# A change to a kernel

A Trainium2 kernel in raw Bass. Each change is traced through the code before it is run; then its result is given, and at the end why.

## The inputs

From the reference program:

~~~python
kernel_name = 'mk_gnn_preln_d2_gnn_r8_6f7f41'
~~~

The reference program's inputs, by name, type and shape:

~~~text
x: float32 [6250, 96]
src: int32 [106250]
dst: int32 [106250]
edge_attr_4: float32 [106250, 4]
edge_weight: float32 [106250]
L0_gnn_W_node: float32 [96, 96]
L0_gnn_b_node: float32 [96]
L0_gnn_g_node: float32 [96]
L0_gnn_beta_node: float32 [96]
L0_gnn_W_edge: float32 [4, 96]
L0_gnn_b_edge: float32 [96]
L0_gnn_g_edge: float32 [96]
L0_gnn_beta_edge: float32 [96]
L0_gnn_W_msg: float32 [288, 96]
L0_gnn_b_msg: float32 [96]
L0_gnn_g_msg: float32 [96]
L0_gnn_beta_msg: float32 [96]
L1_gnn_W1: float32 [96, 96]
L1_gnn_b1: float32 [96]
L1_gnn_W2: float32 [96, 96]
L1_gnn_b2: float32 [96]
~~~

## The kernel

This version passes the check below. Parts that the changes do not touch are left out, as marked.

~~~python
import numpy as np
import concourse.bass as bass
from concourse import mybir
ALU = mybir.AluOpType
ACT = mybir.ActivationFunctionType
AX = mybir.AxisListType
F32 = mybir.dt.float32
BF16 = mybir.dt.bfloat16
I32 = mybir.dt.int32
ds = bass.ds
N, D, E, DE = 6250, 96, 106250, 4
EPS = 1e-5
P = 128
TQ, QC, RC = 4, 4, 4
QE = TQ * P
NCH = -(-E // (QE * QC * RC)) * RC
NQ = NCH * QC
NT = NQ * TQ
EP = NT * P
NIT = NCH // RC
GC = RC - 1
QR = QC * RC
TR = QR * TQ
CT = QC * TQ
LASTV = E - (NQ - 1) * QE
QB = NQ // 2
NCOL = NT + TR
W = 64
# ... lines 29 to 31 left out
NB, NPART = 50, 125
HB = 5
NIB = NB // (2 * HB)
HALVES = ((0, 3), (3, HB))
# ... lines 36 to 38 left out
CREDIT = QR
def nth(n):
    return n + 1 + CREDIT
class Kernel:
    pass
def allocate(nc, k):
# ... lines 45 to 52 left out
    k.xs = sb("xs", [NPART, NB, D])
    k.nfT = sb("nfT", [P, N])
    k.aggT = sb("aggT", [P, NPAD])
    k.tables = sb("tables", [NPART, NB, 2, D])
    k.gathered = sb("gathered", [P, TR, D])
    k.src_cols = sb("src_cols", [P, NCOL], I32)
    k.src_stage = sb("src_stage", [P, TR], I32)
# ... lines 60 to 69 left out
    k.w_node = sb("w_node", [P, D])
# ... lines 71 to 77 left out
    k.b_gcn = sb("b_gcn", [NPART, 2, D])
    k.b_msg_row = sb("b_msg_row", [P, D])
    k.sq_sum = sb("sq_sum", [1, D])
    k.dinv = sb("dinv", [NPART, NB])
    k.rstd = sb("rstd", [NPART, NB])
    k.shift = sb("shift", [NPART, NB])
    k.stats = sb("stats", [NPART, NB, 6])
    k.small = sb("small", [NPART, 4, NB])
    k.deg = sb("deg", [NPART, 3, NB])
    k.edge_stats = sb("edge_stats", [D, NQ, 6])
    k.node_stats = sb("node_stats", [D, 2 * NIB * 2, 6])
# ... lines 89 to 92 left out
    ring = k.gathered[:, :, :].rearrange("p t d -> p (t d)")
    hT_at = TR * D - 2 * HB * NPART
    k.hT = ring[:, hT_at:].rearrange("p (a b c) -> p a b c", a=2, b=HB)
    k.h = ring[0:NPART, hT_at - 2 * HB * D:hT_at].rearrange("p (a b c) -> p a b c", a=2, b=HB)
# ... lines 97 to 108 left out
    k.estack = view([2, QC * QE], BF16, KS)
    k.edgeT = view([2, QE])
    passes_at = at[0]
    k.drow = view([2, QC * QE], BF16)
    k.p2w = view([2 * QC, 2 * D], BF16)
# ... lines 114 to 120 left out
    k.p2_room = view([2, NB // XL * NS * D], BF16, NPART)
    at[0] = 0
    k.sumT = view([2, HB, NPART])
    k.nodeT = view([2, HB, NPART])
    k.mix_room = view([2, HB, D], parts=NPART)
    k.bank = [nc.alloc_psum_tensor(f"bank{i}", [P, 512], F32) for i in range(8)]
    k.gather_tab = nc.dram_tensor("gather_tab", [N, D], F32).ap()
    k.stash_tab = nc.dram_tensor("stash_tab", [P, NIT, CT * D], F32).ap()
# ... lines 129 to 137 left out
def named(nc, k, *names):
    for n in names:
        if n not in k.sems:
            k.sems[n] = nc.alloc_semaphore(n)
    return [k.sems[n] for n in names]
def linker(eng, sem):
    n = [0]
    def link(ins):
        n[0] += 1
        ins.then_inc(sem, 1)
        eng.wait_ge(sem, n[0])
    return link
COLUMNS = ("L0_gnn_b_node", "L0_gnn_g_node", "L0_gnn_beta_node", "L0_gnn_b_edge", "L0_gnn_g_edge",
           "L0_gnn_beta_edge", "L0_gnn_g_msg", "L0_gnn_beta_msg")
def col(k, name):
    i = COLUMNS.index(name)
    return k.cols[:, i:i + 1]
# ... lines 155 to 162 left out
def move_windows(nc, k, move):
    sems = named(nc, k, "move_link", "move_clipped", "move_stored")
    link_sem, clipped, stored = sems
    with nc.Block() as block:
        @block.vector
        def _(dve):
            link = linker(dve, link_sem)
            link(dve.tensor_scalar(k.rel_rows[:, :, :], k.rel_rows[:, :, :], float(-move), None, ALU.add))
            link(dve.tensor_scalar(k.rel_cols[:, :, :], k.rel_cols[:, :, :], float(-move), None, ALU.add))
            link(dve.tensor_scalar(k.base_all[:, :], k.base_all[:, :], float(move), None, ALU.add))
# ... lines 173 to 179 left out
def affine(dve, link, k, o, what):
    c = k.aff
    link(dve.reciprocal(c[:, o + 3:o + 4], c[:, o + 2:o + 3]))
    link(dve.tensor_tensor(c[:, o + 4:o + 5], c[:, o + 3:o + 4], col(k, f"L0_gnn_g_{what}"), ALU.mult))
    link(dve.tensor_tensor(c[:, o + 5:o + 6], c[:, o:o + 1], c[:, o + 4:o + 5], ALU.mult))
    link(dve.tensor_tensor(c[:, o + 5:o + 6], col(k, f"L0_gnn_beta_{what}"), c[:, o + 5:o + 6], ALU.subtract))
def layernorm_sums(dve, link, k):
    st = k.stats[:, :, :]
    m0, m1, v0, v1 = st[:, :, 1], st[:, :, 4], st[:, :, 2], st[:, :, 5]
    mean, half, var = k.small[:, 0, :], k.small[:, 1, :], k.small[:, 2, :]
    dve.tensor_tensor(mean, m0, m1, ALU.add)
    dve.tensor_tensor(var, v0, v1, ALU.add)
    link(dve.tensor_tensor(half, m0, m1, ALU.subtract))
    link(dve.scalar_tensor_tensor(half, half, 0.25, half, ALU.mult, ALU.mult))
    link(dve.scalar_tensor_tensor(var, var, 1.0 / D, half, ALU.mult, ALU.add))
# ... lines 195 to 197 left out
def tile_of(t, n):
    return t[:, ds(n, 1), :].rearrange("p a d -> p (a d)")
def half_turns(eng, step):
    with eng.Fori(0, NIB - 1) as it:
        for half in range(2):
            step(it * 2 + half, half, True)
    for half in range(2):
        step((NIB - 1) * 2 + half, half, False)
def normal_rows(act, k, g, half, turned, h_done):
    act.wait_ge(turned, nth(g - 2))
    for t in range(HB):
        n = g * HB + t
        ins = act.activation(k.h[:, half, t, :], tile_of(k.xs, n), ACT.Relu,
                             bias=k.shift[:, ds(n, 1)], scale=k.rstd[:, ds(n, 1)])
    ins.then_inc(h_done, 1)
def turn_rows(pe, k, bank, g, half, h_done, hT_done, turned):
    pe.wait_ge(h_done, nth(g))
    pe.wait_ge(hT_done, nth(g - 1))
    for i, (lo, hi) in enumerate(HALVES):
        for t in range(lo, hi):
            ins = pe.transpose(k.bank[bank + i][0:D, (t - lo) * NPART:(t - lo + 1) * NPART], k.h[:, half, t, :],
                               k.ident[0:NPART, 0:NPART])
    ins.then_inc(turned, 1)
def columns_out(dve, k, bank, g, half, turned, products_done, hT_done):
    dve.wait_ge(turned, nth(g))
    dve.wait_ge(products_done, nth(g - 2))
    for i, (lo, hi) in enumerate(HALVES):
        ins = dve.tensor_copy(k.hT[0:D, half, lo:hi, :].rearrange("p t n -> p (t n)"),
                              k.bank[bank + i][0:D, 0:(hi - lo) * NPART])
    ins.then_inc(hT_done, 1)
def tile_of_turn(x, g, t):
    return x[:, :, :].rearrange("p (g t) d -> p g t d", t=HB)[:, ds(g, 1), t, :].rearrange("p a d -> p (a d)")
XL = 5
SB = 4
def first_phase(nc, k, a, ring):
# ... lines 233 to 239 stand in the diff
    sems = named(nc, k, *names)
# ... lines 241 to 247 stand in the diff
    p2_stored = (p2_stored0, p2_stored1)
    x_landed = named(nc, k, *[f"x_landed{i}" for i in range(XL)])
    landed, tab_stored = (rows_landed_a, rows_landed_b), (tab_stored0, tab_stored1)
    message = MessagePass(nc, k, ring)
    stash_landed, k.stash_saved = ({c: nc.alloc_semaphore(f"stash_{name}{c}") for c in range(1, RC)}
                                   for name in ("landed", "saved"))
    NI, CI = NCH // 2, 2
    QI = CI * QC
    FW = DE * EP // P
    room = k.gathered[:, :, :].rearrange("p t d -> p (t d)")
    dst_q = room[0:QB, 0:2 * QE].bitcast(I32).rearrange("p (b e) -> p b e", b=2)
    spans = room[0:QB, 2 * QE:4 * QE].rearrange("p (b e) -> p b e", b=2)
    dst_p = room[:, 4 * QE:4 * QE + NT].bitcast(I32)
    weight_p = room[:, 4 * QE + NT:4 * QE + 2 * NT]
    span_row = k.bank[5][0:1, 0:QB]
# ... lines 263 to 265 left out
    with nc.Block() as block:
        @block.sync
        def _(sp):
# ... lines 269 to 278 left out
            early = [(k.w12[0:D, 0:D], wm[0:D, :]), (k.w12[0:D, D:2 * D], wm[D:2 * D, :]),
                     (k.w_node[0:D, :], a["L0_gnn_W_node"])]
            early += [(k.cols[:, i:i + 1], a[name].unsqueeze(1)) for i, name in enumerate(COLUMNS)]
            for dst, src in early:
                sp.dma_start(dst, src).then_inc(early_landed, 16)
            sp.dma_start(k.src_cols[:, :], a["src"]).then_inc(src_landed, 16)
# ... lines 285 to 293 left out
            late += [(k.b_gcn[:, i, :], a[name].unsqueeze(0).broadcast_to([NPART, D]))
                     for i, name in enumerate(("L1_gnn_b1", "L1_gnn_b2"))]
            for dst, src in late:
                sp.dma_start(dst, src).then_inc(weights_landed, 16)
            for i in range(NS):
                sp.wait_ge(edge_part, i + 1)
# ... lines 300 to 304 left out
            with sp.Fori(0, NIB) as it:
                for half in range(2):
                    g = it * 2 + half
                    sp.wait_ge(copied, nth(g))
                    sp.dma_start(tab[:, ds(g * HB, HB), :], k.tables[:, ds(g * HB, HB), 0, :])\
# ... lines 310 to 317 left out
            with sp.Fori(0, NI) as it:
                for c in range(CI):
                    sp.wait_ge(edge_mm, nth(it * QI + (c - 2) * QC + QC - 1))
# ... lines 321 to 325 left out
            message.sync(sp)
        @block.gpsimd
        def _(pool):
            link = linker(pool, pool_link)
            for t in (k.w12, k.w_node, k.w3, k.w3e):
# ... lines 331 to 343 left out
            for r in range(P // W):
                link(pool.iota(k.node_of_row[r * W:(r + 1) * W, :], [[0, 1]], 0, 1, allow_small_or_imprecise_dtypes=True))
            for t in (k.ones[:, :],):
                link(pool.memset(t, 1.0))
            for t in (k.sq_sum[:, :], k.aff_lhs[:, :, :], k.aff_node[:, :], k.nfT[D:P, :]):
                link(pool.memset(t, 0.0))
            link(pool.memset(k.nfT[D:D + 1, :], 1.0))
            link(pool.memset(k.aggT[:, :], 0.0))
            pool.sem_inc(sums_cleared, 1)
            for i in range(NS - 1):
                pool.wait_ge(edge_part, i + 1)
                pool.tensor_tensor(k.w_edge[:, :], k.w_edge[:, :], k.w_edge_parts[:, i, :], ALU.subtract)\
                    .then_inc(edge_rest, 1)
                pool.tensor_tensor(k.edge_raw, k.edge_raw, k.edge_parts[:, i, :], ALU.subtract).then_inc(edge_rest, 1)
            pool.wait_ge(edge_rest, 2 * (NS - 1))
            edge_parts(k, pool.tensor_copy, NS - 1).then_inc(edge_part, 1)
# ... lines 360 to 366 stand in the diff
                    .then_inc(message.staged, 1)
            pool.wait_ge(message.staged, GC)
            message.gpsimd(pool)
        @block.tensor
        def _(pe):
            for s in (turned, w12_done, products_done):
                pe.sem_inc(s, CREDIT)
            pe.wait_ge(consts_ready, 1)
            pe.wait_ge(span_ready, 1)
# ... lines 376 to 382 stand in the diff
                pe.wait_ge(hT_done, nth(g))
                pe.wait_ge(copied, nth(g - 1))
                for t in range(HB):
# ... lines 386 to 401 stand in the diff
                    n = it * QI + q
                    if q % QC == 0:
                        pe.wait_ge(landed[q // QC], it * 16 + 16)
                    pe.wait_ge(edge_act, nth(n - SB))
                    pe.matmul(k.bank[q % SB][0:D, :], k.w_edge_stack[:, :],
                              k.estack[:, q // QC, (q % QC) * QE:(q % QC + 1) * QE], start=True, stop=True)\
                      .then_inc(edge_mm, 1)
            pe.wait_ge(shift_ready, 1)
            pe.matmul(k.bank[2][:, 0:D], k.aff_lhs[:, 0, :], k.w3[0:D, :], start=True, stop=True).then_inc(shift_done, 1)
            pe.wait_ge(w3e_ready, 1)
            pe.wait_ge(flag_done, 1)
            pe.wait_ge(nf_done, nth(2 * NIB - 1))
            message.tensor(pe)
        @block.scalar
        def _(act):
            for s in (h_done, copied):
                act.sem_inc(s, CREDIT)
            act.wait_ge(edge_landed, 32)
            edge_parts(k, act.copy, 0).then_inc(edge_part, 1)
            act.wait_ge(var_ready, 1)
            act.wait_ge(consts_ready, 1)
            act.activation(k.small[:, 3, :], k.small[:, 2, :], ACT.Sqrt, bias=k.eps[0:NPART, :]).then_inc(root_done, 1)
            act.wait_ge(norm_ready, 1)
            def copy_out(g, half, more):
                if more:
                    normal_rows(act, k, g + 2, half, turned, h_done)
                act.wait_ge(w12_done, nth(g))
                for b in range(-(-HB // 2)):
                    tiles = min(2, HB - 2 * b)
                    ins = act.copy(k.tables[:, ds(g * HB + 2 * b, tiles), :, :].rearrange("p a s d -> p (a s d)"),
                                   k.bank[2 + b][0:NPART, 0:tiles * 2 * D])
                ins.then_inc(copied, 1)
            for half in range(2):
                normal_rows(act, k, half, half, turned, h_done)
            half_turns(act, copy_out)
            act.wait_ge(copied, nth(2 * NIB - 1))
            act.wait_ge(parts_stored, 16 * NS)
            for i in range(XL):
                if i >= 2:
                    act.wait_ge(p2_stored[i % 2], 16 * (i // 2))
                for s, at in enumerate((0, 2, 1)):
# ... lines 443 to 446 left out
            act.sem_inc(edge_act, CREDIT)
            with act.Fori(0, NI) as it:
                for q in range(QI):
# ... lines 450 to 452 left out
                    act.activation(edge_buffer(k, q), k.bank[q % SB][0:D, :], ACT.Relu,
                                   bias=col(k, "L0_gnn_b_edge")).then_inc(edge_act, 1)
# ... lines 455 to 457 left out
            message.scalar(act)
        @block.vector
        def _(dve):
            link = linker(dve, dve_link)
            message.credit(dve)
            dve.memset(k.hT[D:P, :, :, :], 0.0).then_inc(hT_done, CREDIT)
            dve.wait_ge(dst_landed, 48)
            link(dve.tensor_copy(k.rel_rows[:, :, :], dst_q))
            link(dve.tensor_reduce(k.base_q[:, :], k.rel_rows[:, :, :], AX.X, ALU.min))
            dve.sem_inc(base_ready, 1)
            link(dve.tensor_tensor(k.rel_rows[:, :, :], k.rel_rows[:, :, :],
                                   k.base_q[:, :].unsqueeze(2).broadcast_to([QB, 2, QE]), ALU.subtract))
            link(dve.scalar_tensor_tensor(spans, k.rel_rows[:, :, :], FAR / 2, k.rel_rows[:, :, :], ALU.is_lt, ALU.mult))
            link(dve.tensor_reduce(k.span[:, 0:1], spans, AX.XY, ALU.max))
            dve.sem_inc(span_ready, 1)
            for b in range(NB):
                if b % XB == 0:
                    dve.wait_ge(x_landed[b // XB], 16)
                ins = dve.bn_stats(k.stats[:, b, :], k.xs[:, b, :])
            link(ins)
            layernorm_sums(dve, link, k)
            dve.sem_inc(var_ready, 1)
# ... lines 480 to 505 stand in the diff
                    dve.wait_ge(p2_part, NS * i + s + 1)
                    dve.tensor_tensor(rest, rest, p2_piece(k, i % 2)[:, :, at, :], ALU.subtract).then_inc(p2_rest, 1)
            dve.wait_ge(base_back, 16)
            dve.wait_ge(cols_ready, 2)
            link(dve.tensor_tensor(k.rel_cols[:, :, :], k.rel_cols[:, :, :],
                                   k.base_all[:, :].unsqueeze(2).broadcast_to([P, NQ, TQ]), ALU.subtract))
            clip_windows(dve, link, k, clipped)
            dve.wait_ge(span_turned, 1)
            link(dve.tensor_reduce(k.span[0:1, 1:2], span_row, AX.X, ALU.max))
            link(dve.tensor_scalar(k.flag[:, :], k.span[0:1, 1:2], float(W), None, ALU.is_ge))
            dve.sem_inc(flag_done, 1)
            dve.wait_ge(parts_stored, 16 * NS)
            link(dve.memset(k.edgeT[D:P, :, :], 0.0))
            link(dve.memset(k.edgeT[D:D + 1, :, :], 1.0))
            dve.sem_inc(edge_stat, CREDIT)
            with dve.Fori(0, NI) as it:
                for q in range(QI):
                    n = it * QI + q
                    dve.wait_ge(edge_act, nth(n))
                    dve.bn_stats(tile_of(k.edge_stats, n), edge_buffer(k, q)).then_inc(edge_stat, 1)
            dve.wait_ge(edge_stat, nth(NQ - 1))
            link(dve.bn_stats(k.edge_stats[:, NQ - 1, :], edge_buffer(k, NQ - 1)[:, 0:LASTV]))
# ... lines 528 to 532 left out
            dve.wait_ge(sums_cleared, 1)
# ... lines 534 to 538 left out
            link(dve.tensor_tensor(k.w3e[D:D + 1, :], k.bank[2][D:D + 1, 0:D], k.b_msg_row[D:D + 1, :], ALU.add))
            dve.sem_inc(w3e_ready, 1)
            message.vector(dve)
    end_phase(nc, sems + x_landed + message.sems)
def load_stack(sp, k, room, chunk):
    return sp.dma_start(k.estack[:, room, :], k.edge_tab[:, ds(chunk * QC * QE, QC * QE)].unsqueeze(0)
                        .broadcast_to([NS, NS * DE, QC * QE]))
# ... lines 546 to 552 left out
def gather_tiles(pool, k, c, landed):
    for t in range(c * CT, (c + 1) * CT):
        pool.indirect_dma_start(k.gathered[:, t, :], None, k.gather_tab,
                                bass.IndirectOffsetOnAxis(ap=k.src_stage[:, t:t + 1], axis=0)).then_inc(landed[c], 16)
def stash_place(n):
    return 1 + (n - NIT) % GC
def stash_uses(c):
    return sum(stash_place(n) == c for n in range(NIT))
def stash_rows(pool, k, landed, saved, staged, turns):
    def gather(n, i):
        c = stash_place(i)
        pool.tensor_copy(k.src_stage[:, c * CT:(c + 1) * CT], k.src_cols[:, ds(n * TR, CT)]).then_inc(staged, 1)
        pool.wait_ge(staged, n + 1)
        pool.sem_inc(turns, 1)
        gather_tiles(pool, k, c, landed)
    def save(n, i, times):
        c = stash_place(i)
        pool.wait_ge(landed[c], times * (16 * CT))
        pool.sem_inc(turns, 1)
        pool.dma_start(k.stash_tab[:, ds(n, 1), :].rearrange("p a w -> p (a w)"),
                       k.gathered[:, c * CT:(c + 1) * CT, :].rearrange("p t d -> p (t d)")).then_inc(saved[c], 16)
    for i in range(GC):
        gather(i, i)
        if i >= 1:
            save(i - 1, i - 1, 1)
    with pool.Fori(1, NIT // GC) as it:
        for i in range(GC):
            pool.wait_ge(saved[stash_place(i)], it * 16)
            pool.sem_inc(turns, 1)
            gather(it * GC + i, i)
            save(it * GC + i - 1, (i - 1) % GC, it + 1 if i else it)
    for n in range(NIT - NIT % GC, NIT):
        pool.wait_ge(saved[stash_place(n)], n // GC * 16)
        gather(n, n)
        save(n - 1, n - 1, (n - 1) // GC + 1)
    save(NIT - 1, NIT - 1, (NIT - 1) // GC + 1)
    for c in range(1, RC):
        pool.wait_ge(saved[c], stash_uses(c) * 16)
def gather_rows(pool, k, ring, staged, used, turns, first):
    with pool.Fori(0, NIT) as it:
        for c in range(first, RC):
            pool.wait_ge(staged, it * (RC - first) + c - first + 1)
            pool.wait_ge(used, nth(it * QR + c * QC + QC - 1 - QR))
            pool.sem_inc(turns, 1)
            gather_tiles(pool, k, c, ring)
    for c in range(first, RC):
        pool.wait_ge(ring[c], NIT * 16 * CT)
def stage_first(act, k, staged, first):
    for c in range(first, RC):
        act.copy(k.src_stage[:, c * CT:(c + 1) * CT], k.src_cols[:, c * CT:(c + 1) * CT]).then_inc(staged, 1)
def stage_next(act, k, it, c, ring, staged):
    act.wait_ge(ring[c], it * (16 * CT) + 16 * CT)
    act.copy(k.src_stage[:, c * CT:(c + 1) * CT], k.src_cols[:, ds((it + 1) * TR + c * CT, CT)]).then_inc(staged, 1)
def window_base(eng, k, n):
    return eng.value_load(k.base_int[0:1, ds(n, 1)], min_val=0, max_val=N)
def turns_of_quads(eng, step):
    with eng.Fori(0, NIT - 1) as it:
        step(it, False)
    step(NIT - 1, True)
class MessagePass:
    def __init__(self, nc, k, ring):
        self.k, self.ring = k, ring
        self.sems = named(nc, k, "staged", "turns", "add_done", "edge_product", "edge_relu",
                          "onehotT_done", "onehot_done", "pre_done", "relu_done", "square_done", "seg_done", "sum_done",
                 "rows_landed0", "rows_landed1", "est_landed0", "est_landed1", "p2_landed0", "p2_landed1",
                          "reloaded")
        (self.staged, self.turns, self.add_done, self.edge_product, self.edge_relu, self.onehotT_done,
         self.onehot_done, self.pre_done, self.relu_done, self.square_done, self.seg_done, self.sum_done) = self.sems[0:12]
        self.rows_landed, self.est_landed, self.p2_landed = self.sems[12:14], self.sems[14:16], self.sems[16:18]
        self.reloaded = self.sems[18]
    def gpsimd(self, pool):
        gather_rows(pool, self.k, self.ring, self.staged, self.add_done, self.turns, 1)
    def sync(self, sp):
        k, ring = self.k, self.ring
        with sp.Fori(0, NIT) as it:
            for c in range(RC):
                last = it * QR + (c - 2) * QC + QC - 1
                i = it * RC + c
                sp.wait_ge(self.edge_product, nth(last))
                load_stack(sp, k, c % 2, i).then_inc(self.est_landed[c % 2], 16)
                sp.wait_ge(self.onehotT_done, nth(last))
                sp.dma_start(k.drow[:, c % 2, :], k.rel_tab[ds(i * QC, QC), :].rearrange("q e -> (q e)")
                             .unsqueeze(0).broadcast_to([P, QC * QE])).then_inc(self.rows_landed[c % 2], 16)
                if c == 0:
                    sp.wait_ge(k.stash_saved[stash_place(0)], 16)
                    sp.wait_ge(self.add_done, nth(it * QR + QC - 1 - QR))
                    sp.dma_start(k.gathered[:, 0:CT, :].rearrange("p t d -> p (t d)"),
                                 k.stash_tab[:, ds(it, 1), :].rearrange("p a w -> p (a w)")).then_inc(self.reloaded, 16)
                if c == 1:
                    for s in range(1, RC):
                        sp.wait_ge(k.stash_saved[s], stash_uses(s) * 16)
                bases = [window_base(sp, k, it * QR + c * QC + q) for q in range(QC)]
                sp.wait_ge(self.pre_done, nth(last))
                for q in range(QC):
                    slot = (c % 2) * QC + q
                    sp.dma_start(k.p2w[0:W, slot, :], k.p2_tab[ds(bases[q], W), 0:2 * D]).then_inc(self.p2_landed[c % 2], 16)
                    sp.dma_start(k.p2w[W:P, slot, 0:D], k.p2_tab[ds(bases[q], W), 2 * D:3 * D])\
                      .then_inc(self.p2_landed[c % 2], 16)
    def tensor(self, pe):
        k, ring = self.k, self.ring
        for s in (self.edge_product, self.pre_done, self.seg_done):
            pe.sem_inc(s, CREDIT)
        def edge(it, q):
            it, q = it + q // QR, q % QR
            if q % QC == 0:
                pe.wait_ge(self.est_landed[q // QC % 2], it * (16 * RC // 2) + 16 * (q // QC // 2 + 1))
            pe.wait_ge(self.edge_relu, nth(it * QR + q - 2))
            pe.matmul(k.bank[q % 2][0:D, :], k.w_edge_stack[:, :],
                      k.estack[:, q // QC % 2, (q % QC) * QE:(q % QC + 1) * QE], start=True, stop=True)\
              .then_inc(self.edge_product, 1)
        def message(it, q):
            it, q = it + q // QR, q % QR
            n = it * QR + q
            c = q // QC
            if q % QC == 0:
                pe.wait_ge(self.p2_landed[c % 2], it * (32 * QC * RC // 2) + 32 * QC * (c // 2 + 1))
            pe.wait_ge(self.edge_relu, nth(n))
            pe.wait_ge(self.onehotT_done, nth(n))
            pe.wait_ge(self.add_done, nth(n - 2))
            slot = (c % 2) * QC + q % QC
            for j in range(TQ):
                out = k.bank[2 + q % 2][:, j * D:(j + 1) * D]
# ... lines 675 to 677 left out
                ins = pe.matmul(out, k.edgeT[:, q % 2, e], k.w3e[:, :], start=False, stop=True)
            ins.then_inc(self.pre_done, 1)
        def sums(it, q):
            n = it * QR + q
# ... lines 682 to 684 left out
            for j in range(TQ):
                pe.matmul(k.bank[4 + q % 2][0:D + 2, 0:W], k.msg[:, q % 2, j, 0:D + 2], k.onehot[:, q % 2, j, :],
                          start=(j == 0), stop=(j == TQ - 1))
            for j in range(TQ):
                ins = pe.matmul(k.bank[6 + q % 2][0:1, 0:D], k.msg[:, q % 2, j, D:D + 1],
                                k.msg_sq[:, q % 2, j, :], start=(j == 0), stop=(j == TQ - 1))
            ins.then_inc(self.seg_done, 1)
        def turn(it, last):
            for q in range(1, QR if last else QR + 1):
                if not last or q + 1 < QR:
                    edge(it, q + 1)
                message(it, q)
                sums(it, q - 1)
            if last:
                sums(it, QR - 1)
        edge(0, 0)
        edge(0, 1)
        message(0, 0)
        turns_of_quads(pe, turn)
    def stage_first(self, act):
        stage_first(act, self.k, self.staged, 1)
    def scalar(self, act):
        k, ring = self.k, self.ring
        for s in (self.edge_relu, self.relu_done, self.square_done):
            act.sem_inc(s, CREDIT)
        def edge(it, q):
            it, q = it + q // QR, q % QR
            n = it * QR + q
            act.wait_ge(self.edge_product, nth(n))
            act.wait_ge(self.pre_done, nth(n - 2))
            act.activation(k.edgeT[0:D, q % 2, :], k.bank[q % 2][0:D, :], ACT.Relu,
                           bias=col(k, "L0_gnn_b_edge")).then_inc(self.edge_relu, 1)
        def turn(it, last):
            for q in range(QR):
                n = it * QR + q
                if not last or q + 1 < QR:
                    edge(it, q + 1)
                if q % QC == 0 and q // QC >= 1:
                    stage_next(act, k, it, q // QC, ring, self.staged)
                act.wait_ge(self.add_done, nth(n))
# ... lines 725 to 731 left out
    def credit(self, dve):
        for s in (self.add_done, self.onehotT_done, self.onehot_done, self.sum_done):
            dve.sem_inc(s, CREDIT)
    def vector(self, dve):
        k, ring = self.k, self.ring
        def targets_by_node(it, q):
            it, q = it + q // QR, q % QR
            n = it * QR + q
            c = q // QC
            if q % QC == 0:
                dve.wait_ge(self.rows_landed[c % 2], it * (16 * RC // 2) + 16 * (c // 2 + 1))
            dve.wait_ge(self.pre_done, nth(n - 2))
            dve.tensor_scalar(k.onehotT[:, q % 2, :], k.drow[:, c % 2, (q % QC) * QE:(q % QC + 1) * QE],
                              k.node_of_row[:, :], None, ALU.is_equal).then_inc(self.onehotT_done, 1)
        def targets_by_edge(it, q):
            it, q = it + q // QR, q % QR
            n = it * QR + q
            dve.wait_ge(self.seg_done, nth(n - 2))
            dve.tensor_copy(k.msg[:, q % 2, :, D:D + 2], k.edge_cols[:, ds(n * TQ, TQ), :])
            dve.tensor_tensor(k.onehot[:, q % 2, :, :], k.iota[:, :].unsqueeze(1).broadcast_to([P, TQ, W]),
                              k.rel_cols[:, ds(n, 1), :].rearrange("p a j -> p (a j)").unsqueeze(2)
                              .broadcast_to([P, TQ, W]), ALU.is_equal).then_inc(self.onehot_done, 1)
        def add_sums(it, q):
            n = it * QR + q
# ... lines 756 to 758 left out
            window = k.aggT[0:D + 2, ds(base, W)]
            dve.tensor_tensor(window, window, k.bank[4 + q % 2][0:D + 2, 0:W], ALU.add)
            dve.tensor_tensor(k.sq_sum[:, :], k.sq_sum[:, :], k.bank[6 + q % 2][0:1, 0:D], ALU.add)\
               .then_inc(self.sum_done, 1)
        def add_rows(it, q):
            it, q = it + q // QR, q % QR
            n = it * QR + q
            if q == 0:
                dve.wait_ge(self.reloaded, it * 16 + 16)
            elif q % QC == 0:
                dve.wait_ge(ring[q // QC], it * (16 * CT) + 16 * CT)
            dve.wait_ge(self.pre_done, nth(n))
            dve.wait_ge(self.relu_done, nth(n - 2))
            dve.tensor_tensor(k.pre[:, q % 2, :, :], k.gathered[:, q * TQ:(q + 1) * TQ, :],
                              k.bank[2 + q % 2][:, 0:TQ * D].rearrange("p (j d) -> p j d", j=TQ), ALU.add)\
               .then_inc(self.add_done, 1)
        def turn(it, last):
            for q in range(1, QR if last else QR + 1):
                if not last or q + 1 < QR:
                    targets_by_node(it, q + 1)
                add_rows(it, q)
                if not last or q + 1 < QR:
                    targets_by_edge(it, q + 1)
                add_sums(it, q - 1)
            if last:
                add_sums(it, QR - 1)
# ... lines 785 to 790 left out
def message_pass(nc, k, ring):
    message = MessagePass(nc, k, ring)
    with nc.Block() as block:
        @block.gpsimd
        def _(pool):
            message.gpsimd(pool)
        @block.sync
        def _(sp):
            message.sync(sp)
        @block.tensor
        def _(pe):
            message.tensor(pe)
        @block.scalar
        def _(act):
            message.stage_first(act)
            message.scalar(act)
        @block.vector
        def _(dve):
            message.credit(dve)
            message.vector(dve)
    end_phase(nc, message.sems)
def gcn_pass(nc, k, ring, layer=None):
    sems = named(nc, k, "staged", "turns", "onehot_done", "seg_done", "sum_done",
                 "pick_done", "own_link")
    staged, turns, onehot_done, seg_done, sum_done, pick_done, own_link = sems
    with nc.Block() as block:
        @block.gpsimd
        def _(pool):
            gather_rows(pool, k, ring, staged, seg_done, turns, 0)
        @block.scalar
        def _(act):
            stage_first(act, k, staged, 0)
            with act.Fori(0, NIT) as it:
                for c in range(RC):
                    stage_next(act, k, it, c, ring, staged)
        @block.tensor
        def _(pe):
            pe.sem_inc(seg_done, CREDIT)
            with pe.Fori(0, NIT) as it:
                for q in range(QR):
                    n = it * QR + q
                    if q % QC == 0:
                        pe.wait_ge(ring[q // QC], it * (16 * CT) + 16 * CT)
                    pe.wait_ge(onehot_done, nth(n))
                    pe.wait_ge(sum_done, nth(n - 2))
                    for j in range(TQ):
                        ins = pe.matmul(k.bank[q % 2][0:D, 0:W], k.gathered[:, q * TQ + j, :], k.onehot[:, q % 2, j, :],
                                        start=(j == 0), stop=(j == TQ - 1))
                    ins.then_inc(seg_done, 1)
        @block.vector
        def _(dve):
            for s in (sum_done, onehot_done, pick_done):
                dve.sem_inc(s, CREDIT)
            if layer is not None:
                link = linker(dve, own_link)
                own = k.tables[:, :, 0, :]
                link(dve.tensor_tensor(own, own, k.dinv[:, :].unsqueeze(2).broadcast_to([NPART, NB, D]), ALU.mult))
                link(dve.tensor_tensor(own, own, k.b_gcn[:, layer, :].unsqueeze(1).broadcast_to([NPART, NB, D]), ALU.add))
            def weights(it, q):
                n = it * QR + q
                dve.wait_ge(seg_done, nth(n - 2))
                hot = k.onehot[:, q % 2, :, :]
                dve.tensor_tensor(hot, k.iota[:, :].unsqueeze(1).broadcast_to([P, TQ, W]),
                                  k.rel_cols[:, ds(n, 1), :].rearrange("p a j -> p (a j)").unsqueeze(2)
                                  .broadcast_to([P, TQ, W]), ALU.is_equal).then_inc(pick_done, 1)
                dve.wait_ge(pick_done, nth(n))
                dve.tensor_tensor(hot, hot, k.edge_cols[:, ds(n * TQ, TQ), 1:2].broadcast_to([P, TQ, W]), ALU.mult)\
                   .then_inc(onehot_done, 1)
            def add_sums(it, q):
# ... lines 860 to 864 left out
                dve.tensor_tensor(window, window, k.bank[q % 2][0:D, 0:W], ALU.add).then_inc(sum_done, 1)
# ... lines 866 to 886 left out
def copy_sums(act, k, g, half, read, copied):
    by_tile = k.aggT[:, 0:N].rearrange("k (p b) -> k b p", b=NB)
    act.wait_ge(read, nth(g - 2))
    act.copy(k.sumT[:, half, :, :], by_tile[:, ds(g * HB, HB), :]).then_inc(copied, 1)
def clear_sums(pool, k, copied, cleared):
    pool.wait_ge(copied, nth(2 * NIB - 1))
    pool.memset(k.aggT[0:D, :], 0.0).then_inc(cleared, 1)
    pool.wait_ge(cleared, 1)
def between_phase(nc, k):
# ... lines 896 to 901 left out
    with nc.Block() as block:
# ... lines 903 to 906 left out
        def _(pe):
# ... lines 908 to 910 left out
            for i in range(2):
                ins = pe.matmul(k.bank[1][:, i * D:(i + 1) * D], k.aff_lhs[:, i, :], k.ident[0:D, 0:D],
                                start=True, stop=True)
            ins.then_inc(maps_done, 1)
            pe.sem_inc(sum_product, CREDIT)
            pe.wait_ge(maps_ready, 2)
            with pe.Fori(0, NIB) as it:
                for half in range(2):
# ... lines 919 to 922 left out
                    for t in range(HB):
                        out = k.bank[2 + half][0:NPART, t * (D + 1):(t + 1) * (D + 1)]
                        pe.matmul(out, k.sumT[:, half, t, :], k.aff_msg[:, :], start=True, stop=False)
                        ins = pe.matmul(out, k.nodeT[:, half, t, :], k.aff_node[:, :], start=False, stop=True)
                    ins.then_inc(sum_product, 1)
# ... lines 928 to 935 left out
        def _(act):
            act.sem_inc(node_copied, CREDIT)
            act.sem_inc(sum_copied, CREDIT)
            act.wait_ge(var_ready, 1)
            for o in (8, 16):
                ins = act.activation(c[:, o + 2:o + 3], c[:, o + 1:o + 2], ACT.Sqrt, bias=k.eps[0:D, :])
            ins.then_inc(root_done, 1)
            with act.Fori(0, NIB) as it:
                for half in range(2):
                    g = it * 2 + half
                    copy_sums(act, k, g, half, sum_product, sum_copied)
                    act.copy(k.nodeT[:, half, :, :].rearrange("p t n -> p (t n)"),
                             k.nfT[:, ds(g * HB * NPART, HB * NPART)]).then_inc(node_copied, 1)
            act.wait_ge(deg_ready, 1)
            act.activation(k.deg[:, 1, :], k.deg[:, 0, :], ACT.Sqrt)
            act.activation(k.small[:, 3, :], k.small[:, 2, :], ACT.Sqrt, bias=k.eps[0:NPART, :]).then_inc(deg_root, 1)
            act.wait_ge(norm_ready, 1)
            act.sem_inc(table.h_done, CREDIT)
# ... lines 954 to 957 left out
        def _(dve):
# ... lines 959 to 979 left out
            dve.sem_inc(added, CREDIT)
            with dve.Fori(0, NIB) as it:
                for half in range(2):
# ... lines 983 to 988 left out
                    dve.tensor_tensor(xt, xt, got[:, :, 0:D], ALU.add).then_inc(added, 1)
# ... lines 990 to 992 left out
            dve.wait_ge(added, nth(2 * NIB - 1))
# ... lines 994 to 1013 left out
class TableProduct:
    def __init__(self, nc, k, layer):
# ... lines 1016 to 1018 left out
        self.h_done, self.turned, self.hT_done, self.products_done, self.scaled, stored0, stored1 = self.sems
        self.stored = (stored0, stored1)
    def credit_tensor(self, pe):
        for s in (self.turned, self.products_done):
            pe.sem_inc(s, CREDIT)
    def credit_vector(self, dve):
        dve.sem_inc(self.scaled, CREDIT)
        dve.memset(self.k.hT[D:P, :, :, :], 0.0).then_inc(self.hT_done, CREDIT)
    def turn(self, pe, g, half):
        turn_rows(pe, self.k, 4, g, half, self.h_done, self.hT_done, self.turned)
    def products(self, pe, g, half):
        k = self.k
        pe.wait_ge(self.hT_done, nth(g))
        pe.wait_ge(self.scaled, nth(g - 2))
        for t in range(HB):
            ins = pe.matmul(k.bank[6 + half][0:NPART, t * D:(t + 1) * D], k.hT[:, half, t, :],
                            k.w_gcn[:, self.layer, :], start=True, stop=True)
        ins.then_inc(self.products_done, 1)
    def columns(self, dve, g, half):
        columns_out(dve, self.k, 4, g, half, self.turned, self.products_done, self.hT_done)
    def scale(self, dve, g, half):
        k = self.k
        dve.wait_ge(self.products_done, nth(g))
# ... lines 1042 to 1044 left out
    def sync(self, sp):
# ... lines 1046 to 1053 left out
        for s in self.stored:
            sp.wait_ge(s, NIB * 16)
def by_node(k, g):
    return k.dinv[:, ds(g * HB, HB)].unsqueeze(2).broadcast_to([NPART, HB, D])
def turn_sums(pe, k, g, half, copied, read, turned):
    pe.wait_ge(copied, nth(g))
    pe.wait_ge(read, nth(g - 2))
    for t in range(HB):
        ins = pe.transpose(k.bank[half][0:NPART, t * D:(t + 1) * D], k.sumT[0:D, half, t, :], k.ident[0:D, 0:D])
    ins.then_inc(turned, 1)
def mix_rows(dve, k, g, half, turned, spread, mixed):
    u = k.mix_room[:, half, :, :]
    dve.wait_ge(turned, nth(g))
# ... lines 1067 to 1069 left out
    dve.tensor_tensor(u, u, k.tables[:, ds(g * HB, HB), 0, :], ALU.add).then_inc(mixed, 1)
def second_table_phase(nc, k):
# ... lines 1072 to 1074 left out
    with nc.Block() as block:
# ... lines 1076 to 1079 left out
        def _(pe):
            pe.sem_inc(sum_turned, CREDIT)
# ... lines 1082 to 1093 left out
        def _(act):
            for s in (sum_copied, table.h_done):
                act.sem_inc(s, CREDIT)
            def rows(g, half):
                act.wait_ge(mixed, nth(g))
                act.wait_ge(table.turned, nth(g - 2))
                act.activation(k.h[:, half, :, :], k.mix_room[:, half, :, :], ACT.Relu).then_inc(table.h_done, 1)
# ... lines 1101 to 1110 left out
        def _(dve):
            for s in (spread, mixed):
                dve.sem_inc(s, CREDIT)
            table.credit_vector(dve)
            def mix(g, half):
                dve.wait_ge(table.h_done, nth(g - 2))
# ... lines 1117 to 1131 left out
def output_phase(nc, k, out):
# ... lines 1133 to 1136 left out
    with nc.Block() as block:
        @block.scalar
        def _(act):
            act.sem_inc(sum_copied, CREDIT)
# ... lines 1141 to 1144 left out
        def _(pe):
            pe.sem_inc(sum_turned, CREDIT)
# ... lines 1147 to 1150 left out
        def _(dve):
            for s in (spread, mixed, out_done):
                dve.sem_inc(s, CREDIT)
# ... lines 1154 to 1163 left out
        def _(sp):
            with sp.Fori(0, NIB) as it:
                for half in range(2):
                    g = it * 2 + half
                    sp.wait_ge(out_done, nth(g))
                    sp.dma_start(rows[:, ds(g * HB, HB), :], k.xs[:, ds(g * HB, HB), :]).then_inc(stored[half], 16)
            sp.wait_ge(stored0, NIB * 16)
            sp.wait_ge(stored1, NIB * 16)
def gnn_kernel(nc, a, out):
# ... lines 1173 to 1175 left out
    rings = [[nc.alloc_semaphore(f"{name}_landed{c}") for c in range(RC)] for name in ("message", "first", "second")]
# ... lines 1177 to 1208 left out
~~~

## The check

Each version is built for the chip and then run in the instruction-level simulator with its race detector on. The run must end, and the outputs must be finite and agree with the reference within bounds. A version can fail by a data race, a semaphore race, a deadlock, NaN or inf, wrong values, a read of memory that it has not written, or a refusal by the build. The simulator fills memory that was never written with NaN and refuses most reads of bytes that still belong to an earlier tile.

## Change 1, to the kernel above

~~~diff
--- before.py
+++ after.py
@@ -233,7 +233,7 @@
     names = ("cleared", "consts_ready", "sums_cleared", "pool_link", "dve_link", "dst_landed", "src_landed",
              "edge_landed", "early_landed", "weights_landed", "base_ready", "base_stored", "base_back", "span_ready",
              "span_turned", "clipped", "rel_stored", "var_ready", "root_done", "norm_ready", "h_done", "turned",
-             "hT_done", "w12_done", "products_done", "copied", "nf_done", "tab_stored0", "tab_stored1", "edge_part", "edge_rest",
+             "hT_done", "w12_done", "hT_kept", "products_done", "copied", "nf_done", "tab_stored0", "tab_stored1", "edge_part", "edge_rest",
              "parts_stored", "stack_ready", "flag_done", "rows_landed_a", "rows_landed_b", "edge_mm", "edge_act", "edge_stat",
              "edge_var", "edge_root", "shift_ready", "shift_done", "w3e_ready", "buffers_ready",
              "p2_part", "p2_rest", "p2_stored0", "p2_stored1", "cols_ready", "stash_turns", "stash_staged")
@@ -241,7 +241,7 @@
     (cleared, consts_ready, sums_cleared, pool_link, dve_link, dst_landed, src_landed,
      edge_landed, early_landed, weights_landed, base_ready, base_stored, base_back, span_ready,
      span_turned, clipped, rel_stored, var_ready, root_done, norm_ready, h_done, turned,
-     hT_done, w12_done, products_done, copied, nf_done, tab_stored0, tab_stored1, edge_part, edge_rest,
+     hT_done, w12_done, hT_kept, products_done, copied, nf_done, tab_stored0, tab_stored1, edge_part, edge_rest,
      parts_stored, stack_ready, flag_done, rows_landed_a, rows_landed_b, edge_mm, edge_act, edge_stat,
      edge_var, edge_root, shift_ready, shift_done, w3e_ready, buffers_ready,
      p2_part, p2_rest, p2_stored0, p2_stored1, cols_ready, stash_turns, stash_staged) = sems
@@ -360,7 +360,7 @@
             pool.wait_ge(src_landed, 16)
             for s in tab_stored:
                 pool.wait_ge(s, 16 * NIB)
-            pool.wait_ge(products_done, nth(2 * NIB - 1))
+            pool.wait_ge(w12_done, nth(2 * NIB - 1))
             stash_rows(pool, k, stash_landed, k.stash_saved, stash_staged, stash_turns)
             for c in range(1, RC):
                 pool.tensor_copy(k.src_stage[:, c * CT:(c + 1) * CT], k.src_cols[:, c * CT:(c + 1) * CT])\
@@ -376,7 +376,7 @@
             pe.transpose(span_row, k.span[:, 0:1], k.ident[0:QB, 0:QB]).then_inc(span_turned, 1)
             pe.wait_ge(early_landed, 16 * (3 + len(COLUMNS)))
             def turn(g, half):
-                turn_rows(pe, k, 0, g, half, h_done, hT_done, turned)
+                turn_rows(pe, k, 0, g, half, h_done, hT_kept, turned)
             def products(g, half, more):
                 if more or half == 0:
                     turn(g + 1, 1 - half)
@@ -386,16 +386,19 @@
                     ins = pe.matmul(k.bank[2 + t // 2][0:NPART, (t % 2) * 2 * D:(t % 2 + 1) * 2 * D],
                                     k.hT[:, half, t, :], k.w12[:, :], start=True, stop=True)
                 ins.then_inc(w12_done, 1)
-                pe.wait_ge(nf_done, nth(g - 1))
-                for i, (lo, hi) in enumerate(HALVES):
-                    ins = pe.matmul(k.bank[6 + i][0:D, 0:(hi - lo) * NPART], k.w_node[:, :],
-                                    k.hT[:, half, lo:hi, :].rearrange("p t n -> p (t n)"), start=True, stop=True)
-                ins.then_inc(products_done, 1)
             turn(0, 0)
             half_turns(pe, products)
+            with pe.Fori(0, NIB) as it:
+                for half in range(2):
+                    g = it * 2 + half
+                    pe.wait_ge(nf_done, nth(g - 2))
+                    for i, (lo, hi) in enumerate(HALVES):
+                        ins = pe.matmul(k.bank[(0, 6)[half] + i][0:D, 0:(hi - lo) * NPART], k.w_node[:, :],
+                                        k.aggT[:, ds((g * HB + lo) * NPART, (hi - lo) * NPART)], start=True, stop=True)
+                    ins.then_inc(products_done, 1)
             pe.sem_inc(edge_mm, CREDIT)
             pe.wait_ge(stack_ready, 16 * NS * NS)
-            pe.wait_ge(hT_done, nth(2 * NIB - 1))
+            pe.wait_ge(nf_done, nth(2 * NIB - 1))
             pe.wait_ge(copied, nth(2 * NIB - 1))
             with pe.Fori(0, NI) as it:
                 for q in range(QI):
@@ -480,26 +483,39 @@
             dve.wait_ge(root_done, 1)
             layernorm_map(dve, link, k)
             dve.sem_inc(norm_ready, 1)
-            dve.sem_inc(nf_done, CREDIT)
+            for s in (nf_done, hT_kept):
+                dve.sem_inc(s, CREDIT)
             dve.wait_ge(early_landed, 16 * (3 + len(COLUMNS)))
             dve.wait_ge(consts_ready, 1)
-            def nodes(g, half, more):
-                if more or half == 0:
-                    columns_out(dve, k, 0, g + 1, 1 - half, turned, products_done, hT_done)
-                dve.wait_ge(products_done, nth(g))
+            def columns(g, half):
+                columns_out(dve, k, 0, g, half, turned, w12_done, hT_done)
                 for i, (lo, hi) in enumerate(HALVES):
                     w = (hi - lo) * NPART
-                    ins = dve.tensor_scalar(k.nfT[0:D, ds((g * HB + lo) * NPART, w)], k.bank[6 + i][0:D, 0:w],
-                                            col(k, "L0_gnn_b_node"), 0.0, ALU.add, ALU.max)
-                ins.then_inc(nf_done, 1)
-                dve.wait_ge(nf_done, nth(g))
-                for i, (lo, hi) in enumerate(HALVES):
-                    dve.bn_stats(tile_of(k.node_stats, g * 2 + i),
-                                 k.nfT[0:D, ds((g * HB + lo) * NPART, (hi - lo) * NPART)])
-            columns_out(dve, k, 0, 0, 0, turned, products_done, hT_done)
+                    ins = dve.tensor_copy(k.aggT[0:D, ds((g * HB + lo) * NPART, w)], k.bank[i][0:D, 0:w])
+                ins.then_inc(hT_kept, 1)
+            dve.wait_ge(sums_cleared, 1)
+            columns(0, 0)
             dve.wait_ge(edge_rest, 2)
             edge_parts(k, dve.tensor_copy, 1).then_inc(edge_part, 1)
-            half_turns(dve, nodes)
+            columns(1, 1)
+            with dve.Fori(1, NIB) as it:
+                for half in range(2):
+                    columns(it * 2 + half, half)
+            with dve.Fori(0, NIB) as it:
+                for half in range(2):
+                    g = it * 2 + half
+                    dve.wait_ge(products_done, nth(g))
+                    for i, (lo, hi) in enumerate(HALVES):
+                        w = (hi - lo) * NPART
+                        ins = dve.tensor_scalar(k.nfT[0:D, ds((g * HB + lo) * NPART, w)],
+                                                k.bank[(0, 6)[half] + i][0:D, 0:w],
+                                                col(k, "L0_gnn_b_node"), 0.0, ALU.add, ALU.max)
+                    ins.then_inc(nf_done, 1)
+                    dve.wait_ge(nf_done, nth(g))
+                    for i, (lo, hi) in enumerate(HALVES):
+                        dve.bn_stats(tile_of(k.node_stats, g * 2 + i),
+                                     k.nfT[0:D, ds((g * HB + lo) * NPART, (hi - lo) * NPART)])
+            link(dve.memset(k.aggT[0:D, :], 0.0))
             for i in range(XL):
                 rest = k.tables[:, i * XB:(i + 1) * XB, 1, :]
                 for s, at in ((0, 0), (1, 2)):
~~~

### Trace

1. The diff, in order.
   - The names list and the unpacking gain `hT_kept` at the same place, between `w12_done` and `products_done`.
   - Pool: the wait before `stash_rows` changes from `products_done` to `w12_done`. It guards `k.gathered`, which `k.h` and `k.hT` alias.
   - PE `turn`: the second wait inside `turn_rows` is now on `hT_kept`. It guards banks 0 and 1.
   - PE `products`: the node matmul is removed. A new loop after `half_turns` reads `aggT` and `w_node` and writes banks 0,1 (half 0) or 6,7 (half 1). The wait before the edge loop moves from `hT_done` to `nf_done`.
   - DVE: credit for `hT_kept`. `columns` copies banks 0,1 to `hT` and then to `aggT`. A separate loop makes `nfT` and the statistics, then `aggT[0:D]` is cleared. An early `wait_ge(sums_cleared, 1)` is added.

2. Names and counts. Both lists insert `hT_kept` after `w12_done`, so the unpacking is aligned. CREDIT = QR = 16 and nth(n) = n + 17. NIB = 50/10 = 5, so g runs 0..9. `hT_kept` gets 16 from the credit and one per `columns` call: g=0, g=1, then `Fori(1, 5)` gives g=2..9. The total is 26 = nth(9). `nf_done`, `products_done` and `w12_done` also end at 26. No wait exceeds 26.

3. First trips of the turning pipeline.
   - PE turn(0,0) waits `h_done` ≥ 17 and `hT_kept` ≥ 16, met by the DVE credit.
   - DVE columns(0,0) waits `turned` ≥ 17 and `w12_done` ≥ 15, the latter met by PE credit.
   - PE products(0): turn(1,1) waits `hT_kept` ≥ 17, which the last aggT copy of g=0 raises. Only then are banks 0,1 rewritten. The same DVE queue is strict FIFO, and bank 1's copy carries the increment after bank 0's.
   - PE then waits `hT_done` ≥ 17 and multiplies into banks 2, 3, 4.

   Is there a cycle? columns(1) waits `turned` ≥ 18 and `w12_done` ≥ 16; turn(1) needs `h_done` ≥ 18 and kept(0). None appears. The edge part work sits between columns(0) and columns(1), as it sat between g=0 and g=1 before. `edge_rest` ≥ 2 needs Pool, which needs `edge_part` ≥ 1 from ACT, raised before ACT's normalisation waits. That closes.

4. Middle trip, g=4: columns(4) rewrites `hT` half 0 after `w12_done` ≥ 19 = nth(2). The node product no longer reads `hT`, so the last reader of half 0 is the g=2 w12 matmul group. The question whether `w12_done` is enough closes on `k.hT[:, half, t, :], k.w12[:, :]` being the sole remaining read.

5. Operands of the new matmul. `k.aggT` is [P, NPAD], all 128 partitions. Rows 96..127 come from Pool's linked `memset(k.aggT[:, :], 0.0)`, before `sem_inc(sums_cleared, 1)`. DVE waits `sums_cleared` before its first aggT write. PE reads aggT after observing `hT_kept`, which follows. `k.w_node` is [P, D]; Pool's first loop names it beside w12 and its rows 0..95 are loaded under `early_landed`. The moving widths are 3·125 = 375 and 2·125 = 250 columns, 1500 and 1000 bytes of fp32, within a 2 KiB bank. The last column is 9·625+625 = 6250 = N. Could the early `sums_cleared` wait hang? Between the iota lines and the increment, the printed Pool lines contain only linked memsets. Lines 331 to 343 are left out and are not guessed at.

6. Pool's changed wait. `w12_done` ≥ 26 means the g=9 matmuls have read `hT`. PE matmuls complete in program order, so the transposes have finished reading `h`. DVE's last write of `hT` preceded the matmul through `hT_done`. The kept copies write `aggT`, outside `gathered`. The table stores are covered by `tab_stored`. This place closes for `h` and `hT`.

7. Boundary from turning to the node loop. The last PE turn is in products(8): `more` is False and half is 0, so turn(9,1) runs after `hT_kept` ≥ 25 = nth(8). It writes banks 0,1 for g=9. products(9) has half 1 and no more, so it issues no turn. It waits `hT_done` ≥ 26 and `copied` ≥ 25, issues five w12 matmuls to banks 2..4, and then the node loop begins.
   - g=0, half 0: `pe.wait_ge(nf_done, nth(-2))` asks for 15, and the DVE credit gave 16 long before.
   - The matmul writes `k.bank[(0, 6)[0] + i]`, i.e. bank 0 then bank 1, on partitions 0..95.

   Who still reads banks 0 and 1? DVE columns(9): two copies to `hT`, the second raising `hT_done` to 26, then `tensor_copy(k.aggT[0:D, ...], k.bank[i][0:D, 0:w])` for i = 0, 1, raising `hT_kept` to 26 at the end. PE has seen `hT_done` 26, which covers only the first pair.

8. Does anything else order those two reads before the write? `copied` ≥ 25 is ACT's copy of g=8; ACT waits on `w12_done`, not on a g=9 event of DVE. The only later wait is `nf_done` ≥ 15. `hT_kept` ≥ 26 is waited for nowhere: its only waiter is `turn_rows`, up to nth(8) = 25. So the node product of g=0 into banks 0,1 is unordered with the g=9 aggT copies out of them. The Trainium skill's PSUM page gives a same bank and quadrant access by TensorE write and VectorE read as a collision, and asks for a semaphore guard. The five w12 matmuls give only a delay, not an order. If the write won, aggT for g=9 would also receive wrong columns.

9. Other trips of the node loop. g=1 writes banks 6,7, not used before by this phase's printed remaining work, and reads aggT of g=1, covered by kept(8). g=2 writes banks 0,1 after `nf_done` ≥ 17, raised by DVE after it read g=0's product. That increment also follows all of columns(9) on the DVE queue. From g=2 on, both the banks and the aggT reads are therefore ordered, the g=9 slice included. Only g=0 is exposed.

10. End of the phase. DVE waits `products_done` ≥ 26 before its last evacuation, so the `aggT[0:D]` memset follows every PE read. It is linked, so it finishes before later DVE work such as window additions. The bn_stats reads follow `nf_done` ≥ nth(g). The edge loop writes banks 0..3 after `nf_done` ≥ 26 and `copied` ≥ 26, so node product reads and w12 reads have ended.

11. Weighing. Counts, operands, aggT initialisation and slot reuse hold. The one fault lies at the hand-over: the PE write of bank 0 (then 1) for node product g=0, against the DVE copies from banks 0,1 to aggT for g=9, with `hT_done` standing where the completion of the second copies is needed. The missing order exists on every schedule and is reached before any output. The forecast is a data race on PSUM banks 0 and 1.

Verdict before the run: it fails with a data race (chance of passing: 5 in 100).

### Result

The version failed with a data race.

~~~text
PsumBankConflict: PSUM bank conflict (core 0): PE WRITE(bank0) and the earlier DVE READ(bank0) both use PSUM bank 0, partitions 0-31, and nothing orders them: the earlier instruction is DVE instruction #104 and engine PE is only synchronized with DVE instructions through #103.
Prior Instruction I-3382 : DVE TensorCopy out=[dt.float32@aggT_set:R[DVE_tmp_3391][[6314, 96], [1, 375]]] in=[dt.float32@bank0_set:[[512, 96], [1, 375]]] 
Current Instruction I-1452 :  PE Matmult out=[dt.float32@bank0_set:[[512, 96], [1, 375]]] in=[dt.float32@aggT_set:R[PE_tmp_1450][[6314, 128], [1, 375]], dt.float32@w_node_set:[[96, 128], [1, 96]]] start_tensor_calc=True stop_tensor_calc=True tile_size=(128, 128) tile_position=(0, 0) 
~~~

## Trying a fix

Steps 7 and 8 found this fault. PE I-1452 is the g=0 node matmul into `bank0`; DVE I-3382, instruction #104, is the 375-column `aggT` copy. `hT_done` covers only through #103. The repair must wait for `hT_kept` at `nth(2 * NIB - 1)` before the node loop.

~~~diff
--- before.py
+++ after.py
@@ -389,4 +389,5 @@
             turn(0, 0)
             half_turns(pe, products)
+            pe.wait_ge(hT_kept, nth(2 * NIB - 1))
             with pe.Fori(0, NIB) as it:
                 for half in range(2):
~~~

The wait asks for 26, which is the credit of 16 plus ten calls of `columns`, so it is reachable. DVE raises it without any event of the node loop, so no cycle arises. It covers the reads of both banks and every slice of `aggT`. Trips from g=2 on are already held by `nf_done`. The remaining risk is a second fault in the left-out lines that this race hid, perhaps around the early `sums_cleared` wait; that seems small. Chance of passing: 91 in 100.

The patched version passed the check.

The run confirms that the added wait cures the fault in the simulator; the patched version was not run on a chip. The 26 adds up, and the early `sums_cleared` wait did not hang. The patch keeps the whole change and gives up only overlap between the last `aggT` copies and the first node matmuls. Raising `hT_done` for this phase after the `aggT` copies would also order them, but would hold back the w12 matmuls.

## Why change 1 failed

Before the change `hT_done` followed the last read of the turning banks, and node products went to banks 6 and 7, so PE's wait on it ordered its later writes of banks 0 and 1; banks 6 and 7 had their own wait, on `nf_done`. The deciding rule, an ordered access per bank and quadrant, comes from the Trainium skill's PSUM page. That page has a TensorE write beside a VectorE read raise `PSUM_COLLISION`, with wrong data read, so a chip is exposed when the two overlap, and also when the write lands before the read, because the copy then takes node products instead of the turned columns (not run).

The trace in hindsight. The forecast before the first run was right and by the real cause. Steps 7 and 8 decided it. Step 9 rightly limits the exposure to g=0, and the patched version, with one wait before the loop and none added inside it, agrees. Step 5 left open what the left-out Pool lines do before `sums_cleared`; the failing run had reached the node loop, so the early wait did not hang. The counts and slot reuse in steps 2, 4, 6 and 10 agree with the printed code. The failing run did not test what comes after the conflict; the pass of the patched version does, under the simulator.

To carry over. When a second read of a PSUM bank is added after the read that raises a semaphore, check that every later write of that bank by another engine is ordered after the new last read, by a wait on that read or on something that itself follows it, as `nf_done` does from g=2 on. Look above all where a pipelined loop hands its banks to the next loop and the new loop's first waits are met by credit.
